# Rework of the kernel's tail: segment sums in two parts, last output step on its own PSUM bank, base addition shared between engines

A Trainium2 kernel in raw Bass, reviewed for correctness before it was run.

## The reference

~~~python
import numpy as np
import jax
import jax.numpy as jnp
def _softmax(x, axis=-1):
    return jax.nn.softmax(x, axis=axis)
def _gelu(x):
    return jax.nn.gelu(x, approximate=True)
def _silu(x):
    return jax.nn.silu(x)
def _sigmoid(x):
    return jax.nn.sigmoid(x)
def _layernorm(x, axis=-1, eps=1e-05):
    m = jnp.mean(x, axis=axis, keepdims=True)
    v = jnp.var(x, axis=axis, keepdims=True)
    return (x - m) / jnp.sqrt(v + eps)
def _scatter_add(tgt, idx, src, axis=0):
    return tgt.at[idx].add(src)
def _segment_sum(src, seg, n):
    return jax.ops.segment_sum(src, seg, n)
kernel_name = 'mk_gnn_ffn_d1_gnn_r8_46363d'
def setup_inputs(seed: int=0):
    np.random.seed(seed)
    _w = jnp.asarray
    def _rec_inputs():
        import jax
        import jax.numpy as jnp
        _gk = jax.random.key(seed)
        x = -0.0003713 + 1 * jax.random.normal(jax.random.fold_in(_gk, 1), (6250, 256), jnp.float32)
        src = jax.random.randint(jax.random.fold_in(_gk, 2), (100000,), 0, 6250, jnp.int32)
        dst = jnp.minimum((6250 * jax.random.uniform(jax.random.fold_in(_gk, 3), (100000,)) ** 2.0).astype(jnp.int32), 49999)
        _o = jnp.argsort(dst, stable=True)
        src = src[_o]
        dst = dst[_o]
        edge_weight = jax.random.uniform(jax.random.fold_in(_gk, 12), (100000,), jnp.float32, 0.0, 0.999998)
        return (x, src, dst, edge_weight)
    x, src, dst, edge_weight = _rec_inputs()
    def _L0_gnn_setup():
        import jax, jax.numpy as jnp
        import numpy as np
        N_NODES = 6250
        N_EDGES = 100000
        D_IN = 256
        D_OUT = 256
        key = jax.random.key(seed)
        k1, k2, k3, k4, k5 = jax.random.split(key, 5)
        inp = {'input': jax.random.normal(k1, (N_NODES, D_IN), dtype=jnp.float32), 'edge_index': jax.random.randint(k2, (2, N_EDGES), 0, N_NODES, dtype=jnp.int64), 'edge_attr': jax.random.uniform(k3, (N_EDGES,), dtype=jnp.float32), 'W_weight': jax.random.normal(k4, (D_OUT, D_IN), dtype=jnp.float32) / np.sqrt(D_IN), 'W_bias': jax.random.normal(k5, (D_OUT,), dtype=jnp.float32) * 0.01}
        return inp
    _L0_gnn_all = _L0_gnn_setup()
    _L0_gnn_in = {k: v for k, v in _L0_gnn_all.items() if k in ('W_weight', 'W_bias')}
    del _L0_gnn_all
    def _L0_ffn_setup():
        import jax, jax.numpy as jnp
        import numpy as np
        B, T, D, H, L = (16, 512, 256, 256, 2)
        def _lstm(x, W_ih, W_hh, b_ih, b_hh):
            x_proj = jnp.einsum('btd,gd->btg', x, W_ih) + b_ih + b_hh
            h0 = jnp.zeros((x.shape[0], W_hh.shape[1]), x.dtype)
            c0 = jnp.zeros_like(h0)
            def step(carry, xp):
                h, c = carry
                gates = xp + h @ W_hh.T
                i, f, g, o = jnp.split(gates, 4, axis=-1)
                c = jax.nn.sigmoid(f) * c + jax.nn.sigmoid(i) * jnp.tanh(g)
                h = jax.nn.sigmoid(o) * jnp.tanh(c)
                return ((h, c), h)
            _, hs = jax.lax.scan(step, (h0, c0), jnp.swapaxes(x_proj, 0, 1))
            return jnp.swapaxes(hs, 0, 1)
        key = jax.random.key(seed)
        ks = jax.random.split(key, 9)
        s = 1.0 / np.sqrt(H)
        u = lambda k, shape: jax.random.uniform(k, shape, jnp.float32, -s, s)
        return {'x': jax.random.normal(ks[0], (B, T, D), jnp.float32), 'W_ih': u(ks[1], (4 * H, D)), 'W_hh': u(ks[2], (4 * H, H)), 'b_ih': u(ks[3], (4 * H,)), 'b_hh': u(ks[4], (4 * H,)), 'W_lin': u(ks[5], (L, H)), 'b_lin': u(ks[6], (L,)), 'fw_att': jnp.full((1, H), 0.001, jnp.float32), 'bw_att': jnp.full((1, H), 0.001, jnp.float32)}
    _L0_ffn_all = _L0_ffn_setup()
    _L0_ffn_in = {k: v for k, v in _L0_ffn_all.items() if k in ('W_ih', 'W_hh', 'b_ih', 'b_hh', 'W_lin', 'b_lin', 'fw_att', 'bw_att')}
    del _L0_ffn_all
    return {'x': x, 'src': src, 'dst': dst, 'edge_weight': edge_weight, 'L0_gnn_W_weight': _L0_gnn_in['W_weight'], 'L0_gnn_W_bias': _L0_gnn_in['W_bias'], 'L0_ffn_W_ih': _L0_ffn_in['W_ih'], 'L0_ffn_W_hh': _L0_ffn_in['W_hh'], 'L0_ffn_b_ih': _L0_ffn_in['b_ih'], 'L0_ffn_b_hh': _L0_ffn_in['b_hh'], 'L0_ffn_W_lin': _L0_ffn_in['W_lin'], 'L0_ffn_b_lin': _L0_ffn_in['b_lin'], 'L0_ffn_fw_att': _L0_ffn_in['fw_att'], 'L0_ffn_bw_att': _L0_ffn_in['bw_att']}
def reference(x, src, dst, edge_weight, L0_gnn_W_weight, L0_gnn_W_bias, L0_ffn_W_ih, L0_ffn_W_hh, L0_ffn_b_ih, L0_ffn_b_hh, L0_ffn_W_lin, L0_ffn_b_lin, L0_ffn_fw_att, L0_ffn_bw_att):
    import jax
    import jax.numpy as jnp
    def _L0_gnn_ref(input, edge_index, edge_attr, W_weight, W_bias):
        import jax, jax.numpy as jnp
        import numpy as np
        N_NODES = 6250
        N_EDGES = 100000
        D_IN = 256
        D_OUT = 256
        support = jnp.einsum('ni,oi->no', input, W_weight) + W_bias
        row, col = (edge_index[0], edge_index[1])
        messages = support[col] * edge_attr[:, None]
        output = jax.ops.segment_sum(messages, row, num_segments=N_NODES)
        return output
    def _L0_ffn_ref(x, W_ih, W_hh, b_ih, b_hh, W_lin, b_lin, fw_att, bw_att):
        import jax, jax.numpy as jnp
        import numpy as np
        B, T, D, H, L = (16, 512, 256, 256, 2)
        def _lstm(x, W_ih, W_hh, b_ih, b_hh):
            x_proj = jnp.einsum('btd,gd->btg', x, W_ih) + b_ih + b_hh
            h0 = jnp.zeros((x.shape[0], W_hh.shape[1]), x.dtype)
            c0 = jnp.zeros_like(h0)
            def step(carry, xp):
                h, c = carry
                gates = xp + h @ W_hh.T
                i, f, g, o = jnp.split(gates, 4, axis=-1)
                c = jax.nn.sigmoid(f) * c + jax.nn.sigmoid(i) * jnp.tanh(g)
                h = jax.nn.sigmoid(o) * jnp.tanh(c)
                return ((h, c), h)
            _, hs = jax.lax.scan(step, (h0, c0), jnp.swapaxes(x_proj, 0, 1))
            return jnp.swapaxes(hs, 0, 1)
        lstm_out = _lstm(x, W_ih, W_hh, b_ih, b_hh)
        logits = jnp.einsum('bth,lh->btl', lstm_out, W_lin) + b_lin
        g = jax.lax.stop_gradient(jnp.argmax(logits, axis=-1).astype(lstm_out.dtype))[..., None]
        w = g * lstm_out
        inc = jnp.cumsum(w, axis=1)
        prefix = inc - w
        suffix = inc[:, -1:, :] - inc
        return 2.0 * lstm_out + prefix * fw_att + suffix * bw_att
    edge_index = jnp.stack([src, dst])
    x = x + _L0_gnn_ref(_layernorm(x, axis=-1), edge_index, edge_weight, L0_gnn_W_weight, L0_gnn_W_bias)
    x = x + _L0_ffn_ref(_layernorm(x, axis=-1)[None], L0_ffn_W_ih, L0_ffn_W_hh, L0_ffn_b_ih, L0_ffn_b_hh, L0_ffn_W_lin, L0_ffn_b_lin, L0_ffn_fw_att, L0_ffn_bw_att)[0]
    return x
_drawn_inputs = setup_inputs
def setup_inputs(seed=0):
    import zlib
    import numpy as np
    out = dict(_drawn_inputs(seed))
    spreads = {'L0_ffn_fw_att': (0.0010000000474974513, 0.6),
     'L0_ffn_bw_att': (0.0010000000474974513, 0.6)}
    factors = {'L0_ffn_W_hh': 2.759, 'L0_ffn_b_ih': 3.451, 'L0_ffn_b_hh': 3.178, 'L0_ffn_W_lin': 6.603}
    for name, (base, spread) in spreads.items():
        noise = np.random.default_rng([zlib.crc32(name.encode()), seed]).standard_normal(out[name].shape)
        drawn = base * np.exp(spread * noise) if base else spread * noise
        out[name] = jnp.asarray(drawn.astype(out[name].dtype))
    for name, factor in factors.items():
        out[name] = (out[name] * factor).astype(out[name].dtype)
    return out
~~~

## The kernel before

This version passed the check below.

Parts that the change does not touch are left out, as marked.

~~~python
from contextlib import ExitStack
import concourse.bass as bass
from concourse import mybir
N, D, E = 6250, 256, 100000
P = 128
G4 = 4 * D
H = D // 2
EP = 125
EC = E // EP
EMPTY = 64 * P
SEGS, SEGL = 125, 50
NB = SEGL
CC = 20
CHUNKS = EC // CC
SUPERS = CHUNKS // 2
PORTIONS = (10, 30)
BB = NB
RANKED = 8192
BLK = 32
GRP = 2
NPOS = GRP * BLK
SIDE = 5
TIL = tuple(-(-(EP * CC * n + NB * (P - 1)) // P) for n in PORTIONS)
TFROM = (0, TIL[0])
TILES = sum(TIL)
TMAX = max(TIL)
NBLK = tuple(t * P // BLK for t in TIL)
RROWS = tuple(-(-(n + GRP * P) // P) * P for n in NBLK)
RING = 16
HALF = 8
PACE = 12
WIDE = 2 * PACE
AHEAD = 4
HOTS = 8
PSR = 4
WARM = 64
FIFTIETH, FRACTION = 5243, 18
LEAD = WARM - SEGL
LAG = 3
XW = SEGS + 2
XC = 8 * XW
TOL = 2.0 ** -19
LEAVING = (0, 4, 12, 24, 37, NB)
PIECES = (0, 17, 34, NB)
STORED = 4
FORE, RANKING, MID, BESIDE = 8, 10, 12, 2
UNSCALED = 2 * STORED
GUESS = 0x5F3759DF
HALVES = TIL[1] // PACE
EPS = 1e-5
CLOSED = -1.0e4
def build(nc, A, out, slow_sweeps=SEGS, tol=TOL):
    f32, i32, u8 = mybir.dt.float32, mybir.dt.int32, mybir.dt.uint8
    u32 = mybir.dt.uint32
    bf16 = mybir.dt.bfloat16
    ALU = mybir.AluOpType
    ACT = mybir.ActivationFunctionType
    AX = mybir.AxisListType
    ds = bass.ds
    RMAX = bass.bass_isa.ReduceOp.max
    sup_d = nc.dram_tensor("support_scratch", [N, D], f32).ap()
    rec_d = [nc.dram_tensor(f"record_scratch{p}", [RROWS[p], 2 * BLK], f32).ap() for p in range(2)]
    xp_d = nc.dram_tensor("gate_input_scratch", [SEGL, P, XC], f32).ap()
    with ExitStack() as ctx:
        def sb(name, shape, dt=f32):
            return ctx.enter_context(nc.sbuf_tensor(name, shape, dt))
        def pb(name, shape, dt=f32):
            return ctx.enter_context(nc.psum_tensor(name, shape, dt))
        def sem(name):
            return ctx.enter_context(nc.semaphore(name))
# ... lines 71 to 164 left out
        HOMES = ((0, 25), (25, 35), (35, CHUNKS))
        ROWS = EP + 2
# ... lines 167 to 178 left out
        from_b, row_b = (at(flat_a, 2048 + i * SIDE * GRP * BB, P, SIDE, GRP, BB) for i in range(2))
        pack_i, low_i = (at(flat_a, 7296 + i * TMAX, P, TMAX, dt=i32) for i in range(2))
        act_if = at(flat_c, 4096, P, 2, 2, SEGS)
        prods = at(flat_c, 4600, P, 2, 2, SEGS)
        act_g = at(flat_c, 5100, P, 2, SEGS)
        c_s = at(flat_c, 5350, P, 2, 2, SEGS)
        act_o = at(flat_c, 5850, P, 2, SEGS)
        act_c = at(flat_c, 6100, P, 2, SEGS)
        h_s = at(flat_c, 6350, P, 2, 2, SEGS)
        start = at(flat_c, 6850, P, 2, 2, SEGS)
        gap = at(flat_c, 7350, P, 2, 2, SEGS - 1)
        back = [at(flat_c, 7850 + 130 * x, P, P + 1) for x in range(2)]
        run, diff, base, t_s, t_o, w_even, w_odd = (late[0:SEGS, i * D:(i + 1) * D] for i in range(7))
        total = base
        weighed = (w_even, w_odd)
        own = big_a[0:SEGS, :, :]
        x1 = big_b[0:SEGS, :, :]
        taken_in = [at(flat_c, 8192 + 1024 * q, P, 8, XW) for q in range(2)]
        gate_in = [pr[:, q, 0:XC].rearrange("p (c k) -> p c k", c=8) for q in range(2)]
        bank = [pb(f"bank{i}", [P, 512]) for i in range(8)]
        load_w = sem("load_weights")
        load_g = sem("load_gnn_weights")
        load_c = sem("load_constants")
        load_t = sem("load_tile_numbers")
        load_s = sem("load_sources")
# ... lines 204 to 269 left out
        small_r = sem("bias_and_logit_columns_taken")
        seeded = [sem(f"gates_seeded{x}") for x in range(2)]
        g_r = [sem(f"gates_ready{x}") for x in range(2)]
        a_if = [sem(f"act_i_f_done{x}") for x in range(2)]
        a_g = [sem(f"tanh_g_done{x}") for x in range(2)]
        a_o = [sem(f"act_o_done{x}") for x in range(2)]
        a_c = [sem(f"tanh_c_done{x}") for x in range(2)]
        p_r = [sem(f"state_products_ready{x}") for x in range(2)]
        c_r = [sem(f"c_ready{x}") for x in range(2)]
        h_r = [sem(f"h_ready{x}") for x in range(2)]
        back_r = sem("h_by_segment_in_psum")
        kept = sem("state_kept")
        begun = sem("output_constants_ready")
        anew = sem("sum_begun_anew")
        gate_r = sem("gate_ready")
        terms_r = sem("output_terms_ready")
        step_t = sem("output_products_ready")
        step_s = sem("output_sums_ready")
        run_s = sem("running_sum_extended")
        gapd = sem("gap_measured")
        gapa = sem("gap_over_all")
        flg = sem("flag_ready")
        o_v = sem("outputs_done")
        segt = sem("segment_totals_ready")
        segp = sem("segment_prefix_done")
        res = sem("result_ready")
        out_s = sem("result_stored")
        block = ctx.enter_context(nc.Block())
        STEPS = WARM + SEGL
        STORES = (len(LEAVING) - 1) * 32
        def homes(x, far):
            if far:
                return (bank[4][:, x * 2 * SEGS:(x + 1) * 2 * SEGS].rearrange("p (c k) -> p c k", c=2),
                        bank[5 + x][:, 0:SEGS])
            return act_if[:, x, :, :], act_o[:, x, :]
        SUPPORT_STORES = [32 * ((-(-NB // STORED) + 1 - q) // 2) for q in range(2)]
        def raw(t):
            return pr[0:SEGS, t // STORED % 2, t % STORED * D:(t % STORED + 1) * D]
        def scattered(m):
            return m * (GRP * 16)
        M0 = PORTIONS[0] // 2
        PARTS = ((0, 112), (112, SEGS))
        EARLY = FORE + RANKING + MID
        @block.sync
        def _(sp):
# ... lines 315 to 334 left out
            sp.dma_start(fw[:], A["fw"].partition_broadcast(P)).then_inc(load_w, 16)
            sp.dma_start(bw[:], A["bw"].partition_broadcast(P)).then_inc(load_w, 16)
            for i, name in enumerate(("b_ih", "b_hh", "w_lin")):
                sp.dma_start(rows_8[8 * i:min(8 * i + 8, 20), :], A[name].rearrange("(c p) -> c p", p=P)
# ... lines 339 to 374 left out
            def load_gate_input(u, l, q):
                if not isinstance(u, int) or u >= SEGL + 2:
                    for x in range(2):
                        sp.wait_ge(seeded[x], u - 1)
                row = l if isinstance(l, int) else sp.snap(l)
                sp.dma_start(taken_in[q].rearrange("p c k -> p (c k)"), xp_d[ds(row, 1), :, :].rearrange("o p n -> p (o n)")).then_inc(xp_l[q], 16)
            for q in range(2):
                sp.wait_ge(st2[q], 16 * (SEGL // 2 - 1))
                load_gate_input(SEGL + q, SEGL - LEAD + q, q)
            for q in range(2):
                store_gate_input(SEGL - 2 + q, SEGL - 2 + q - LEAD, q)
            for q in range(2):
                sp.wait_ge(st2[q], 16 * (SEGL // 2))
            with sp.Fori(SEGL // 2 + 1, WARM // 2) as it:
                for q in range(2):
                    load_gate_input(it * 2 + q, it * 2 + (q - LEAD), q)
            with sp.Fori(WARM // 2, STEPS // 2) as it:
                for q in range(2):
                    load_gate_input(it * 2 + q, it * 2 + (q - WARM), q)
            def store_result(nth):
                for i, (first, end) in enumerate(zip(LEAVING, LEAVING[1:])):
                    sp.wait_ge(res, nth * (len(LEAVING) - 1) + i + 1)
                    for a, b in PARTS:
                        sp.dma_start(out.rearrange("(k l) f -> k l f", l=SEGL)[a:b, first:end, :],
                                     own[a:b, first:end, :]).then_inc(out_s, 16)
            store_result(0)
            sp.wait_ge(flg, 1)
            ok = sp.value_load(flag[0:1, 0:1], min_val=0, max_val=1)
            with sp.If(ok == 0):
                with sp.Fori(0, SEGL // 2) as it:
                    for q in range(2):
                        store_gate_input(it * 2 + (SEGL + q), it * 2 + q, q)
                for q in range(2):
                    sp.wait_ge(st2[q], 16 * SEGL)
                with sp.Fori(0, slow_sweeps) as sweep:
                    with sp.Fori(0, SEGL // 2) as it:
                        for q in range(2):
                            load_gate_input(sweep * SEGL + it * 2 + (STEPS + q), it * 2 + q, q)
                store_result(1)
                sp.wait_ge(out_s, STORES * 2)
# ... lines 415 to 417 left out
        def _(pool):
            G = nc.gpsimd
            G.memset(nothing[:, 0:max(RROWS) // P * 2 * BLK], 0.0).then_inc(zeroed, 1)
            pool.wait_ge(rec_zero, 32)
            def add_blocks(p, m, q, rows):
# ... lines 423 to 470 left out
            def gather_place(it, q):
                pool.wait_ge(gst, it * 2 + (halves[0] + q + 1))
                pool.sem_inc(go, 1)
                for n in range(PACE):
                    s = q * PACE + n
                    pool.indirect_dma_start(
                        out=ring[:, s, :], out_offset=None, in_=sup_d,
                        in_offset=bass.IndirectOffsetOnAxis(ap=stg_g[:, q, n:n + 1], axis=0)).then_inc(gat2[s], 16)
            with pool.Fori(0, HALVES // 2) as it:
                for q in range(2):
                    gather_place(it, q)
            gather_place(HALVES // 2, 0)
            def output(j, n, q):
                w = weighed[q]
                pool.wait_ge(terms_r, n + 1)
                if not isinstance(n, int) or n > 0:
                    pool.wait_ge(o_v, n)
                G.tensor_tensor(t_s, run, diff, ALU.mult)
                G.tensor_tensor(t_o, w, bw[0:SEGS, :], ALU.mult).then_inc(step_t, 1)
                pool.wait_ge(step_t, n + 1)
                G.tensor_tensor(run, run, w, ALU.add).then_inc(run_s, 1)
                G.tensor_tensor(t_s, t_s, t_o, ALU.subtract).then_inc(step_s, 1)
                pool.wait_ge(step_s, n + 1)
                mine = own[:, ds(j, 1), :].rearrange("k l f -> k (l f)")
                G.tensor_tensor(mine, mine, t_s, ALU.add).then_inc(o_v, 1)
            pool.wait_ge(begun, 1)
            for q in range(2):
                output(q, q, q)
            with pool.Fori(1, SEGL // 2) as it:
                for q in range(2):
                    output(it * 2 + q, it * 2 + q, q)
            pool.wait_ge(gapd, 1)
            nc.gpsimd.partition_all_reduce(gall[:], gmax[:], P, RMAX).then_inc(gapa, 1)
            pool.wait_ge(flg, 1)
            ok = pool.value_load(flag[0:1, 0:1], min_val=0, max_val=1)
            with pool.If(ok == 0):
                with pool.Fori(0, slow_sweeps) as sweep:
                    with pool.Fori(0, SEGL // 2) as it:
                        for q in range(2):
                            output(it * 2 + q, sweep * SEGL + it * 2 + (SEGL + q), q)
        @block.scalar
        def _(act):
            act.wait_ge(load_c, 16)
            nc.scalar.copy(place_iota[:, 0:LEAD, :], iota[:, SEGL - LEAD:SEGL].rearrange("p (s o) -> p s o", o=1)
                           .broadcast_to([P, LEAD, CC]))
            nc.scalar.copy(place_iota[:, LEAD:NB, :], iota[:, 0:SEGL - LEAD].rearrange("p (s o) -> p s o", o=1)
                           .broadcast_to([P, SEGL - LEAD, CC])).then_inc(iota_r, 1)
            def copy_transposed(t, q, ready, used, out_ready, first=False, at_bank=0):
                act.wait_ge(ready, t + 1)
                if not first:
                    act.wait_ge(used, t - 1)
                nc.scalar.copy(xt[:, q, :, 0:SEGS], bank[at_bank][:, 0:2 * P].rearrange("p (k n) -> p k n", k=2)[
                    :, :, 0:SEGS]).then_inc(out_ready, 1)
            def copy_support(t):
                act.wait_ge(pj, t + 1)
                g = t // STORED
                if g >= 2 and t % STORED == 0:
                    act.wait_ge(st0[g % 2], 32 * (g // 2))
                if t < UNSCALED:
# ... lines 530 to 575 left out
            def take_input(j, q, x, free=None):
# ... lines 577 to 583 left out
                ins.then_inc(xe_r[x], 1)
            def copy_input(j, q, first=False):
                copy_transposed(j, q, xt_p2, pj2[1], xt_r2, first, 2)
            def seed_half(q, x, w, b, home):
                nc.scalar.copy(bank[b + x][:, 0:4 * SEGS].rearrange("p (c k) -> p c k", c=4),
                               home[q][:, 4 * x:4 * x + 4, w:w + SEGS]).then_inc(seeded[x], 1)
            def seed_loaded(u, pair, q, w):
                act.wait_ge(xp_l[q], pair * 16 - (SEGL // 2 * 16 - 16))
                for x in range(2):
                    act.wait_ge(a_o[x], u - 1)
                for x in range(2):
                    seed_half(q, x, w, 2 - 2 * q, taken_in)
            def gates(u, q, x, far, b=None):
# ... lines 597 to 601 left out
                nc.scalar.activation(act_g[:, x, :], g[:, 0:SEGS], ACT.Tanh).then_inc(a_g[x], 1)
                nc.scalar.activation(o_g, g[:, 3 * SEGS:4 * SEGS], ACT.Sigmoid).then_inc(a_o[x], 1)
            def tanh_c(u, q, x):
                act.wait_ge(c_r[x], u + 1)
                nc.scalar.activation(act_c[:, x, :], c_s[:, 1 - q, x, :], ACT.Tanh).then_inc(a_c[x], 1)
            def step(u, q, far=False, b=None):
                gates(u, q, 0, far, b)
                tanh_c(u, q, 0)
                gates(u, q, 1, far, b)
                tanh_c(u, q, 1)
            def take_and_seed(u, q, w):
                for x in range(2):
                    take_input(u, q, x, None if isinstance(u, int) and u < 2 else u - 1)
                    act.wait_ge(xe_r[x], u + 1)
                    if not isinstance(u, int) or u > 0:
                        act.wait_ge(a_o[x], u)
                    seed_half(q, x, w, 0, gate_in)
            def place(it, q, w=0, last=False):
                h = 2 * it + q if isinstance(it, int) else HALVES
                j, u = it * 2 + (q - LAG), it * 2 + (q - LAG - 1)
# ... lines 622 to 691 left out
        def _(dve):
# ... lines 693 to 697 left out
            V = nc.vector
# ... lines 699 to 754 left out
            first_b, row_d = (block_c[:, i, :] for i in range(2))
            V.tensor_tensor(cnt, run_c[:, 1:BB + 1], run_c[:, 0:BB], ALU.subtract).then_inc(cnt_r, 1)
            V.tensor_tensor(cum[:, 0:hb], cum[:, 0:hb], bank[0][0:CHUNKS, 0:hb], ALU.subtract)
            link(V.tensor_tensor(cum[:, hb:], cum[:, hb:], bank[1][0:CHUNKS, 0:hb], ALU.subtract))
# ... lines 759 to 763 left out
            link(V.tensor_tensor_scan(ends, tiles_f, tiles_f, 0.0, ALU.add, ALU.bypass))
            V.tensor_copy(pause[:, 0:1], ones[:, 0:1]).then_inc(ends_r, 1)
            link(V.tensor_tensor(runs_f, ends, tiles_f, ALU.subtract))
            link(V.scalar_tensor_tensor(wi, runs_f, float(P), bank[2][0:CHUNKS, 0:BB], ALU.mult, ALU.add))
# ... lines 768 to 830 left out
            dve.wait_ge(rank_t, 2 * CHUNKS)
            def numbers_of(first, end):
                a, b = first * CC, end * CC
                link(V.tensor_tensor(posf[:, a:b], posf[:, a:b], part_f[:, a:b], ALU.max))
# ... lines 835 to 842 left out
            def spread_blocks(i):
                m = i * SIDE
                V.tensor_tensor(
                    spread[:, m:m + SIDE, :, :].rearrange("p k x b -> p k (x b)"),
                    several(block_c[:].rearrange("p x b -> p (x b)"), SIDE),
                    firsts[:, m:m + SIDE, :].broadcast_to([CHUNKS, SIDE, 2 * BB]), ALU.mult).then_inc(spread_r, 1)
            spread_blocks(0)
            numbers_of(0, PORTIONS[0])
# ... lines 851 to 882 left out
            def copy_records(m):
# ... lines 884 to 886 left out
                V.tensor_copy(stg_r[:, m % 2, :, :].rearrange("p g (r v) -> p v g r", v=2),
                              bank[m % 2][:, 0:2 * NPOS].rearrange("p (v g r) -> p v g r", v=2, g=GRP)).then_inc(evac, 1)
            def unpack(p, first, end, nth, b):
                a = TFROM[p]
                dve.wait_ge(turned, nth)
                V.tensor_copy(w_of[:, a + first:a + end], bank[2 + b][:, 0:end - first])
                link(V.tensor_copy(pack_i[:, first:end], bank[b][:, 0:end - first]))
# ... lines 894 to 896 left out
                link(V.tensor_scalar(rows, w_of[:, a + first:a + end], 0.0, own_row[:], ALU.is_equal, ALU.mult))
                V.tensor_tensor(rows, rows, packed, ALU.max).then_inc(unpacked, 1)
                link(V.tensor_copy(src_of[:, a + first:a + end], low))
                dve.wait_ge(unpacked, nth)
            def unpack_all(p):
                unpack(p, 0, P, 2 * p + 1, 1)
# ... lines 903 to 968 left out
            def moments_of(j, q, row):
                dve.wait_ge(added, PSR + TILES if isinstance(j, int) and j >= SEGL else j * PACE + (
                    PSR + TFROM[1] + LAG * PACE))
                moments_at(j, q, row)
# ... lines 973 to 983 left out
            def spread_of(j, q):
                scaled_to(j, 1)
                every, even, odd = stat(q)
                V.tensor_tensor(sums[0:SEGS, q:q + 1], even, odd, ALU.subtract).then_inc(ln2, 1)
            def square_of(j, q):
                scaled_to(j, 3)
# ... lines 990 to 1020 left out
            def normalise_place(j, q, row):
# ... lines 1022 to 1024 left out
                V.tensor_scalar(xn[0:SEGS, q:q + 1, :], x1[:, ds(row, 1), :], mean[0:SEGS, q:q + 1],
                                rstd[0:SEGS, q:q + 1], ALU.subtract, ALU.mult).then_inc(xn_r2, 1)
            def products(u, q, x, far=False):
                i_f, o_g = homes(x, far)
                kept_c = i_f[:, 1, :] if far else prods[:, x, 1, :]
# ... lines 1030 to 1032 left out
                V.tensor_tensor(prods[:, x, 0, :], i_f[:, 0, :], act_g[:, x, :], ALU.mult).then_inc(p_r[x], 1)
            def state(u, q, x, far=False):
                i_f, o_g = homes(x, far)
                kept_c = i_f[:, 1, :] if far else prods[:, x, 1, :]
                dve.wait_ge(p_r[x], u + 1)
                V.tensor_tensor(c_s[:, 1 - q, x, :], kept_c, prods[:, x, 0, :], ALU.add).then_inc(c_r[x], 1)
            def hidden(u, q, x, far=False):
                i_f, o_g = homes(x, far)
                dve.wait_ge(a_c[x], u + 1)
                V.tensor_tensor(h_s[:, 1 - q, x, :], o_g, act_c[:, x, :], ALU.mult).then_inc(h_r[x], 1)
            def chain(u, q, far=False):
                for x in range(2):
                    products(u, q, x, far)
# ... lines 1046 to 1125 left out
            dve.wait_ge(added, PSR + TFROM[1])
            V.memset(h_s[:, 0, 0, :], 0.0).then_inc(h_r[0], 1)
            V.memset(h_s[:, 0, 1, :], 0.0).then_inc(h_r[1], 1)
            V.memset(c_s[:, 0, :, :], 0.0)
            for t in range(AHEAD):
# ... lines 1131 to 1148 left out
            def terms(n, j, q):
                dve.wait_ge(back_r, n + 1)
                if not isinstance(n, int) or n >= 2:
                    dve.wait_ge(o_v, n - 1)
                h = bank[7][0:SEGS, 0:2 * (P + 1)].rearrange("k (x f) -> k x f", x=2)[:, :, 0:P]
                V.tensor_scalar(gate[:, q:q + 1], bank[7][0:SEGS, P:P + 1], b_gap[:, 0:1], None, ALU.is_gt
                                ).then_inc(gate_r, 1)
                V.scalar_tensor_tensor(own[:, ds(j, 1), :].rearrange("k l (x f) -> k (l x) f", x=2), h, 2.0,
                                       x1[:, ds(j, 1), :].rearrange("k l (x f) -> k (l x) f", x=2), ALU.mult, ALU.add)
                dve.wait_ge(gate_r, n + 1)
                V.tensor_scalar(weighed[q].rearrange("k (x f) -> k x f", x=2), h, gate[:, q:q + 1], None, ALU.mult
                                ).then_inc(terms_r, 1)
            def last_terms(n, j, q):
                dve.wait_ge(back_r, n + 1)
                dve.wait_ge(run_s, n)
                h = bank[7][0:SEGS, 0:2 * (P + 1)].rearrange("k (x f) -> k x f", x=2)[:, :, 0:P]
                V.tensor_scalar(gate[:, q:q + 1], bank[7][0:SEGS, P:P + 1], b_gap[:, 0:1], None, ALU.is_gt
                                ).then_inc(gate_r, 1)
                dve.wait_ge(gate_r, n + 1)
                V.scalar_tensor_tensor(total.rearrange("k (x f) -> k x f", x=2), h, gate[:, q:q + 1],
                                       run.rearrange("k (x f) -> k x f", x=2), ALU.mult, ALU.add).then_inc(segt, 1)
                dve.wait_ge(o_v, n - 1)
                V.scalar_tensor_tensor(own[:, ds(j, 1), :].rearrange("k l (x f) -> k (l x) f", x=2), h, 2.0,
                                       x1[:, ds(j, 1), :].rearrange("k l (x f) -> k (l x) f", x=2), ALU.mult, ALU.add)
                V.tensor_scalar(weighed[q].rearrange("k (x f) -> k x f", x=2), h, gate[:, q:q + 1], None, ALU.mult
                                ).then_inc(terms_r, 1)
            V.tensor_tensor(diff, fw[0:SEGS, :], bw[0:SEGS, :], ALU.subtract)
            V.memset(run, 0.0).then_inc(begun, 1)
            V.tensor_tensor(b_gap[:], b_lin[:, 0:1], b_lin[:, 1:2], ALU.subtract)
            V.tensor_copy(back[0][:, 0:P], ident)
            V.tensor_copy(back[1][:, 1:P + 1], ident)
            V.tensor_tensor(back[0][:, P:P + 1], cols_8[:, 18:19], cols_8[:, 16:17], ALU.subtract)
            V.tensor_tensor(back[1][:, 0:1], cols_8[:, 19:20], cols_8[:, 17:18], ALU.subtract).then_inc(anew, 1)
            with dve.Fori(SEGL // 2, WARM // 2) as it:
                for q in range(2):
                    chain(it * 2 + q, q)
            dve.wait_ge(h_r[1], WARM + 1)
            V.tensor_copy(start[:, 0, :, :], h_s[:, 0, :, :])
            V.tensor_copy(start[:, 1, :, :], c_s[:, 0, :, :])
            chain(WARM, 0, True)
            chain(WARM + 1, 1, True)
            terms(0, 0, 0)
            with dve.Fori(1, SEGL // 2) as it:
                chain(it * 2 + WARM, 0, True)
                terms(it * 2 - 1, it * 2 - 1, 1)
                chain(it * 2 + (WARM + 1), 1, True)
                terms(it * 2, it * 2, 0)
            dve.wait_ge(h_r[1], STEPS + 1)
            last_terms(SEGL - 1, SEGL - 1, 1)
            V.tensor_tensor(gap[:, 0, :, :], h_s[:, 0, :, 0:SEGS - 1], start[:, 0, :, 1:SEGS], ALU.subtract)
            link(V.tensor_tensor(gap[:, 1, :, :], c_s[:, 0, :, 0:SEGS - 1], start[:, 1, :, 1:SEGS], ALU.subtract))
            link(V.tensor_reduce(gmax[:], gap.rearrange("p s x k -> p (s x k)"), AX.X, ALU.max,
                                 apply_absolute_value=True))
            V.tensor_tensor(gmax[:], gmax[:], behind[:], ALU.max).then_inc(gapd, 1)
            def finish(nth, outputs):
                dve.wait_ge(segp, nth + 1)
                dve.wait_ge(o_v, outputs - 1)
                link(V.tensor_tensor(base, bank[5][0:SEGS, D:2 * D], bw[0:SEGS, :], ALU.mult))
                link(V.tensor_tensor(w_even, bank[5][0:SEGS, 0:D], diff, ALU.mult))
                link(V.tensor_tensor(base, base, w_even, ALU.add))
                for i, (first, end) in enumerate(zip(LEAVING, LEAVING[1:])):
                    if end == NB:
                        dve.wait_ge(o_v, outputs)
                    part_o = own[:, first:end, :]
                    V.tensor_tensor(part_o, part_o, base.rearrange("k (o f) -> k o f", o=1).broadcast_to(
                        [SEGS, end - first, D]), ALU.add).then_inc(res, 1)
            finish(0, SEGL)
            dve.wait_ge(gapa, 1)
            V.tensor_scalar(flag[:], gall[0:1, :], tol, None, ALU.is_le).then_inc(flg, 1)
            dve.wait_ge(flg, 1)
            ok = dve.value_load(flag[0:1, 0:1], min_val=0, max_val=1)
            with dve.If(ok == 0):
                dve.wait_ge(out_s, STORES)
                dve.sem_inc(dgo, 1)
                with dve.Fori(0, SEGL // 2) as it:
                    for q in range(2):
                        j, row = it * 2 + (SEGL + q), it * 2 + q
                        moments_at(j, q, row)
                        mean_of(j, q)
# ... lines 1228 to 1238 left out
                with dve.Fori(0, slow_sweeps) as sweep:
                    u0, n0 = sweep * SEGL + STEPS, sweep * SEGL + SEGL
                    dve.wait_ge(o_v, n0)
                    dve.wait_ge(h_r[1], u0 + (sweep + 1))
                    V.tensor_copy(gap[:, 0, :, :], h_s[:, 0, :, 0:SEGS - 1])
                    V.tensor_copy(gap[:, 1, :, :], c_s[:, 0, :, 0:SEGS - 1]).then_inc(kept, 1)
                    dve.wait_ge(kept, sweep + 1)
                    V.memset(run, 0.0)
                    V.memset(h_s[:, 0, :, 0:1], 0.0)
                    V.memset(c_s[:, 0, :, 0:1], 0.0)
                    V.tensor_copy(c_s[:, 0, :, 1:SEGS], gap[:, 1, :, :])
                    for x in range(2):
                        V.tensor_copy(h_s[:, 0, x, 1:SEGS], gap[:, 0, x, :]).then_inc(h_r[x], 1)
                    dve.wait_ge(h_r[1], u0 + (sweep + 2))
                    chain(u0, 0, True)
                    chain(u0 + 1, 1, True)
                    terms(n0, 0, 0)
                    dve.sem_inc(dgo, 1)
                    with dve.Fori(1, SEGL // 2) as it:
                        u, n = sweep * SEGL + it * 2 + STEPS, sweep * SEGL + it * 2 + SEGL
                        chain(u, 0, True)
                        terms(n - 1, it * 2 - 1, 1)
                        chain(u + 1, 1, True)
                        terms(n, it * 2, 0)
                    terms(n0 + (SEGL - 1), SEGL - 1, 1)
                dve.wait_ge(o_v, SEGL * (slow_sweeps + 1))
                V.tensor_copy(total, run).then_inc(segt, 1)
                finish(1, SEGL * (slow_sweeps + 1))
        @block.tensor
        def _(pe):
            mm = nc.tensor.matmul
            hb = BB * CC // 2
            for k in range(CHUNKS):
                if k % SIDE == 0:
                    pe.wait_ge(masked, k // SIDE + 1)
                if k == CHUNKS - SIDE:
                    pe.wait_ge(load_g, 32)
                    for i in range(2):
                        ins = mm(bank[7][:, 0:D], ones, w_gnn[:, i, :], start=i == 0, stop=i == 1)
                    ins.then_inc(w_mean, 1)
                m = mask(k, 1).rearrange("p k b c -> p (k b c)")
                for y in range(2):
                    ins = mm(bank[y][0:CHUNKS, 0:hb], band[0:EP, CHUNKS - 1 - k:2 * CHUNKS - 1 - k],
                             m[:, y * hb:(y + 1) * hb], start=k == 0, stop=k == CHUNKS - 1)
            ins.then_inc(counted, 1)
# ... lines 1284 to 1310 left out
            mm(bank[2][0:CHUNKS, 2 * P:2 * P + BB], both, cnt, start=True, stop=True)
            mm(bank[2][0:CHUNKS, 3 * P:3 * P + BB], half, cnt, start=True, stop=True).then_inc(runs, 1)
            support(0)
            pe.wait_ge(ends_r, 1)
            mm(bank[3][0:NB, 0:2], ends[:, 0:NB], leader, start=True, stop=True).then_inc(ends_t, 1)
            for t in range(1, FORE - 2):
                support(t)
            pe.wait_ge(ge_done, 1)
            mm(bank[2][0:1, 0:512], turn[:], tile_ge[:, 0:512], start=True, stop=True)
            mm(bank[3][0:1, 0:TILES - 512], turn[:], tile_ge[:, 512:TILES], start=True, stop=True).then_inc(table_s, 1)
            for t in range(FORE - 2, FORE):
                support(t)
# ... lines 1323 to 1336 left out
            pe.wait_ge(table_t, 1)
            pe.wait_ge(digits, 16 * 2 * len(HOMES))
            for k in range(CHUNKS):
                ranks(k)
# ... lines 1341 to 1375 left out
            for i in range(1, SUPERS // SIDE):
                blocks_of(i)
            def tile(t, s, nth):
                pe.wait_ge(oh_r, t + 1)
                pe.wait_ge(gat[s % RING], nth * 16)
                pe.wait_ge(added, t + 1)
                mm(bank[4 + s % PSR][0:SEGS, 0:D], oneh[:, s % HOTS, 0:SEGS], ring[:, s % RING, :], start=True, stop=True
# ... lines 1383 to 1405 left out
            for s in range(whole * RING, TIL[0]):
                tile(s, s, s // RING + 1)
            def place_tile(i, s, nth):
                pe.wait_ge(oh_r, i + (TFROM[1] + 1))
                pe.wait_ge(gat2[s], nth * 16)
                pe.wait_ge(added, i + (TFROM[1] + 1))
                mm(bank[4 + s % PSR][0:SEGS, 0:D], oneh[:, s % HOTS, 0:SEGS], ring[:, s, :], start=True, stop=True
                   ).then_inc(prod, 1)
            def turn_input(j, q, first=False):
                pe.wait_ge(xn_r2, j + 1)
                if not first:
# ... lines 1417 to 1522 left out
            recur(SEGL - 1, 1, 0, 0)
            def turn_back(n, q):
                if not isinstance(n, int) or n > 0:
                    pe.wait_ge(terms_r, n)
                mm(bank[7][0:SEGS, 0:P + 1], h_s[:, q, 0, :], back[0], start=True, stop=True)
                mm(bank[7][0:SEGS, P:2 * P + 1], h_s[:, q, 1, :], back[1], start=False, stop=True,
                   skip_group_check=True).then_inc(back_r, 1)
            with pe.Fori(SEGL // 2, WARM // 2) as it:
                for q in range(2):
                    recur(it * 2 + q, q)
            pe.wait_ge(anew, 1)
            recur(WARM, 0)
            recur(WARM + 1, 1)
            turn_back(0, 1)
            with pe.Fori(1, SEGL // 2) as it:
                recur(it * 2 + WARM, 0)
                turn_back(it * 2 - 1, 0)
                recur(it * 2 + (WARM + 1), 1)
                turn_back(it * 2, 1)
            for x in range(2):
                pe.wait_ge(h_r[x], STEPS + 1)
            turn_back(SEGL - 1, 0)
            def prefix(nth):
                pe.wait_ge(segt, nth + 1)
                mm(bank[5][0:SEGS, 0:D], before[0:SEGS, 0:SEGS], total, start=True, stop=True)
                mm(bank[5][0:SEGS, D:2 * D], ones[0:SEGS, 0:SEGS], total, start=True, stop=True).then_inc(segp, 1)
            prefix(0)
            pe.wait_ge(flg, 1)
            ok = pe.value_load(flag[0:1, 0:1], min_val=0, max_val=1)
            with pe.If(ok == 0):
                with pe.Fori(0, SEGL // 2) as it:
                    for q in range(2):
                        turn_input(it * 2 + (SEGL + q), q)
                        for x in range(2):
                            project_input(it * 2 + (SEGL + q), q, x, range(4))
                with pe.Fori(0, slow_sweeps) as sweep:
                    u0, n0 = sweep * SEGL + STEPS, sweep * SEGL + SEGL
                    recur(u0, 0, sweep + 1)
                    recur(u0 + 1, 1, sweep + 1)
                    turn_back(n0, 1)
                    pe.sem_inc(pgo, 1)
                    with pe.Fori(1, SEGL // 2) as it:
                        u, n = sweep * SEGL + it * 2 + STEPS, sweep * SEGL + it * 2 + SEGL
                        recur(u, 0, sweep + 1)
                        turn_back(n - 1, 0)
                        recur(u + 1, 1, sweep + 1)
                        turn_back(n, 1)
                    for x in range(2):
                        pe.wait_ge(h_r[x], u0 + (sweep + SEGL + 2))
                    turn_back(n0 + (SEGL - 1), 0)
                prefix(1)
def kernel(**inputs):
    import numpy as np
    import concourse.bacc as bacc
    from concourse.bass_utils import run_bass_kernel_spmd as run
    def gates_first(a):
        parts = a.reshape(4, 2, H, *a.shape[1:])
        return parts[[2, 0, 1, 3]].swapaxes(0, 1).reshape(a.shape)
    def edges(name, empty):
        laid = np.full(EP * EC, empty, a[name].dtype)
        laid[:E] = a[name]
        return laid
    a = {k: np.asarray(val) for k, val in inputs.items()}
    consts = np.zeros((5, P, P), np.float32)
    consts[0] = np.eye(P)
    consts[1] = np.arange(P)[None, :]
    consts[2] = np.triu(np.ones((P, P)), 1)
    consts[3] = np.eye(P, k=1)
    consts[4] = 1.0
# ... lines 1592 to 1602 left out
    aps = {k[3:]: nc.dram_tensor(k, val.shape, mybir.dt.from_np(val.dtype), kind="ExternalInput").ap()
           for k, val in arrays.items()}
    out = nc.dram_tensor("out", (N, D), mybir.dt.float32, kind="ExternalOutput").ap()
# ... lines 1606 to 1609 left out
~~~

## The change

The tail after the last recurrent step is a serial chain, and the change shortens it. The cross-segment sums over the first 48 steps are multiplied early into bank 3, and only the last two steps' contribution is accumulated afterwards. The last step's hidden state is turned into bank 2, so it need not wait for bank 7. The vector engine then adds the per-segment base from PSUM to rows 0 to 41, while GpSimd finishes rows 42 to 49. Stores leave in the order in which rows are expected to be ready, and the gap test moves in between.

~~~diff
--- before.py
+++ after.py
@@ -39,9 +39,10 @@
 LAG = 3
 XW = SEGS + 2
 XC = 8 * XW
 TOL = 2.0 ** -19
-LEAVING = (0, 4, 12, 24, 37, NB)
+LEAVING = (0, 4, 12, 24, 33, 42, NB)
+SENT = (0, 1, 2, 5, 3, 4)
 PIECES = (0, 17, 34, NB)
 STORED = 4
 FORE, RANKING, MID, BESIDE = 8, 10, 12, 2
 UNSCALED = 2 * STORED
@@ -187,9 +188,9 @@
         h_s = at(flat_c, 6350, P, 2, 2, SEGS)
         start = at(flat_c, 6850, P, 2, 2, SEGS)
         gap = at(flat_c, 7350, P, 2, 2, SEGS - 1)
         back = [at(flat_c, 7850 + 130 * x, P, P + 1) for x in range(2)]
-        run, diff, base, t_s, t_o, w_even, w_odd = (late[0:SEGS, i * D:(i + 1) * D] for i in range(7))
+        run, diff, base, t_s, t_o, w_even, w_odd, before_part = (late[0:SEGS, i * D:(i + 1) * D] for i in range(8))
         total = base
         weighed = (w_even, w_odd)
         own = big_a[0:SEGS, :, :]
         x1 = big_b[0:SEGS, :, :]
@@ -278,8 +279,9 @@
         c_r = [sem(f"c_ready{x}") for x in range(2)]
         h_r = [sem(f"h_ready{x}") for x in range(2)]
         back_r = sem("h_by_segment_in_psum")
         kept = sem("state_kept")
+        apart = sem("states_subtracted")
         begun = sem("output_constants_ready")
         anew = sem("sum_begun_anew")
         gate_r = sem("gate_ready")
         terms_r = sem("output_terms_ready")
@@ -292,11 +294,16 @@
         o_v = sem("outputs_done")
         segt = sem("segment_totals_ready")
         segp = sem("segment_prefix_done")
         res = sem("result_ready")
+        res_last = sem("last_rows_ready")
+        base_m = sem("segment_base_in_psum")
+        base_c = sem("segment_base_copied")
         out_s = sem("result_stored")
         block = ctx.enter_context(nc.Block())
         STEPS = WARM + SEGL
+        WHOLE_BASE = bank[6][0:SEGS, D:2 * D]
+        LAST_ROWS = len(LEAVING) - 2
         STORES = (len(LEAVING) - 1) * 32
         def homes(x, far):
             if far:
                 return (bank[4][:, x * 2 * SEGS:(x + 1) * 2 * SEGS].rearrange("p (c k) -> p c k", c=2),
@@ -391,10 +398,14 @@
             with sp.Fori(WARM // 2, STEPS // 2) as it:
                 for q in range(2):
                     load_gate_input(it * 2 + q, it * 2 + (q - WARM), q)
             def store_result(nth):
-                for i, (first, end) in enumerate(zip(LEAVING, LEAVING[1:])):
-                    sp.wait_ge(res, nth * (len(LEAVING) - 1) + i + 1)
+                for i in SENT:
+                    first, end = LEAVING[i], LEAVING[i + 1]
+                    if i == LAST_ROWS:
+                        sp.wait_ge(res_last, nth + 1)
+                    else:
+                        sp.wait_ge(res, nth * LAST_ROWS + i + 1)
                     for a, b in PARTS:
                         sp.dma_start(out.rearrange("(k l) f -> k l f", l=SEGL)[a:b, first:end, :],
                                      own[a:b, first:end, :]).then_inc(out_s, 16)
             store_result(0)
@@ -479,27 +490,39 @@
             with pool.Fori(0, HALVES // 2) as it:
                 for q in range(2):
                     gather_place(it, q)
             gather_place(HALVES // 2, 0)
-            def output(j, n, q):
+            def output(j, n, q, extend=True):
                 w = weighed[q]
                 pool.wait_ge(terms_r, n + 1)
                 if not isinstance(n, int) or n > 0:
                     pool.wait_ge(o_v, n)
                 G.tensor_tensor(t_s, run, diff, ALU.mult)
                 G.tensor_tensor(t_o, w, bw[0:SEGS, :], ALU.mult).then_inc(step_t, 1)
                 pool.wait_ge(step_t, n + 1)
-                G.tensor_tensor(run, run, w, ALU.add).then_inc(run_s, 1)
+                if isinstance(n, int) and n == SEGL - 2:
+                    pool.wait_ge(segp, 1)
+                if extend:
+                    G.tensor_tensor(run, run, w, ALU.add).then_inc(run_s, 1)
                 G.tensor_tensor(t_s, t_s, t_o, ALU.subtract).then_inc(step_s, 1)
                 pool.wait_ge(step_s, n + 1)
                 mine = own[:, ds(j, 1), :].rearrange("k l f -> k (l f)")
                 G.tensor_tensor(mine, mine, t_s, ALU.add).then_inc(o_v, 1)
             pool.wait_ge(begun, 1)
             for q in range(2):
                 output(q, q, q)
-            with pool.Fori(1, SEGL // 2) as it:
+            with pool.Fori(1, SEGL // 2 - 1) as it:
                 for q in range(2):
                     output(it * 2 + q, it * 2 + q, q)
+            output(SEGL - 2, SEGL - 2, 0)
+            output(SEGL - 1, SEGL - 1, 1, False)
+            def finish_last_rows(nth, outputs):
+                pool.wait_ge(base_c, nth + 1)
+                pool.wait_ge(o_v, outputs)
+                rows_left = own[:, LEAVING[-2]:NB, :]
+                G.tensor_tensor(rows_left, rows_left, base.rearrange("k (o f) -> k o f", o=1).broadcast_to(
+                    [SEGS, NB - LEAVING[-2], D]), ALU.add).then_inc(res_last, 1)
+            finish_last_rows(0, SEGL)
             pool.wait_ge(gapd, 1)
             nc.gpsimd.partition_all_reduce(gall[:], gmax[:], P, RMAX).then_inc(gapa, 1)
             pool.wait_ge(flg, 1)
             ok = pool.value_load(flag[0:1, 0:1], min_val=0, max_val=1)
@@ -507,8 +530,9 @@
                 with pool.Fori(0, slow_sweeps) as sweep:
                     with pool.Fori(0, SEGL // 2) as it:
                         for q in range(2):
                             output(it * 2 + q, sweep * SEGL + it * 2 + (SEGL + q), q)
+                finish_last_rows(1, SEGL * (slow_sweeps + 1))
         @block.scalar
         def _(act):
             act.wait_ge(load_c, 16)
             nc.scalar.copy(place_iota[:, 0:LEAD, :], iota[:, SEGL - LEAD:SEGL].rearrange("p (s o) -> p s o", o=1)
@@ -1159,18 +1183,19 @@
                 V.tensor_scalar(weighed[q].rearrange("k (x f) -> k x f", x=2), h, gate[:, q:q + 1], None, ALU.mult
                                 ).then_inc(terms_r, 1)
             def last_terms(n, j, q):
                 dve.wait_ge(back_r, n + 1)
-                dve.wait_ge(run_s, n)
-                h = bank[7][0:SEGS, 0:2 * (P + 1)].rearrange("k (x f) -> k x f", x=2)[:, :, 0:P]
-                V.tensor_scalar(gate[:, q:q + 1], bank[7][0:SEGS, P:P + 1], b_gap[:, 0:1], None, ALU.is_gt
+                h = bank[2][0:SEGS, 0:2 * (P + 1)].rearrange("k (x f) -> k x f", x=2)[:, :, 0:P]
+                V.tensor_scalar(gate[:, q:q + 1], bank[2][0:SEGS, P:P + 1], b_gap[:, 0:1], None, ALU.is_gt
                                 ).then_inc(gate_r, 1)
                 dve.wait_ge(gate_r, n + 1)
+                dve.wait_ge(terms_r, n)
                 V.scalar_tensor_tensor(total.rearrange("k (x f) -> k x f", x=2), h, gate[:, q:q + 1],
-                                       run.rearrange("k (x f) -> k x f", x=2), ALU.mult, ALU.add).then_inc(segt, 1)
-                dve.wait_ge(o_v, n - 1)
+                                       weighed[1 - q].rearrange("k (x f) -> k x f", x=2), ALU.mult, ALU.add
+                                       ).then_inc(segt, 1)
                 V.scalar_tensor_tensor(own[:, ds(j, 1), :].rearrange("k l (x f) -> k (l x) f", x=2), h, 2.0,
                                        x1[:, ds(j, 1), :].rearrange("k l (x f) -> k (l x) f", x=2), ALU.mult, ALU.add)
+                dve.wait_ge(o_v, n - 1)
                 V.tensor_scalar(weighed[q].rearrange("k (x f) -> k x f", x=2), h, gate[:, q:q + 1], None, ALU.mult
                                 ).then_inc(terms_r, 1)
             V.tensor_tensor(diff, fw[0:SEGS, :], bw[0:SEGS, :], ALU.subtract)
             V.memset(run, 0.0).then_inc(begun, 1)
@@ -1195,25 +1220,31 @@
                 terms(it * 2, it * 2, 0)
             dve.wait_ge(h_r[1], STEPS + 1)
             last_terms(SEGL - 1, SEGL - 1, 1)
             V.tensor_tensor(gap[:, 0, :, :], h_s[:, 0, :, 0:SEGS - 1], start[:, 0, :, 1:SEGS], ALU.subtract)
-            link(V.tensor_tensor(gap[:, 1, :, :], c_s[:, 0, :, 0:SEGS - 1], start[:, 1, :, 1:SEGS], ALU.subtract))
-            link(V.tensor_reduce(gmax[:], gap.rearrange("p s x k -> p (s x k)"), AX.X, ALU.max,
-                                 apply_absolute_value=True))
-            V.tensor_tensor(gmax[:], gmax[:], behind[:], ALU.max).then_inc(gapd, 1)
-            def finish(nth, outputs):
-                dve.wait_ge(segp, nth + 1)
-                dve.wait_ge(o_v, outputs - 1)
-                link(V.tensor_tensor(base, bank[5][0:SEGS, D:2 * D], bw[0:SEGS, :], ALU.mult))
-                link(V.tensor_tensor(w_even, bank[5][0:SEGS, 0:D], diff, ALU.mult))
-                link(V.tensor_tensor(base, base, w_even, ALU.add))
-                for i, (first, end) in enumerate(zip(LEAVING, LEAVING[1:])):
-                    if end == NB:
-                        dve.wait_ge(o_v, outputs)
+            V.tensor_tensor(gap[:, 1, :, :], c_s[:, 0, :, 0:SEGS - 1], start[:, 1, :, 1:SEGS], ALU.subtract
+                            ).then_inc(apart, 1)
+            def largest_gap():
+                dve.wait_ge(apart, 1)
+                link(V.tensor_reduce(gmax[:], gap.rearrange("p s x k -> p (s x k)"), AX.X, ALU.max,
+                                     apply_absolute_value=True))
+                V.tensor_tensor(gmax[:], gmax[:], behind[:], ALU.max).then_inc(gapd, 1)
+            def finish(nth, outputs, sums_in):
+                dve.wait_ge(segp, nth + 2)
+                dve.wait_ge(o_v, outputs - (NB - LEAVING[-2]))
+                V.tensor_tensor(before_part, sums_in[0:SEGS, 0:D], diff, ALU.mult)
+                link(V.tensor_tensor(base, sums_in[0:SEGS, D:2 * D], bw[0:SEGS, :], ALU.mult))
+                V.tensor_tensor(WHOLE_BASE, base, before_part, ALU.add).then_inc(base_m, 1)
+                dve.wait_ge(base_m, nth + 1)
+                for i, (first, end) in enumerate(zip(LEAVING[:-1], LEAVING[1:-1])):
                     part_o = own[:, first:end, :]
-                    V.tensor_tensor(part_o, part_o, base.rearrange("k (o f) -> k o f", o=1).broadcast_to(
+                    V.tensor_tensor(part_o, part_o, WHOLE_BASE.rearrange("k (o f) -> k o f", o=1).broadcast_to(
                         [SEGS, end - first, D]), ALU.add).then_inc(res, 1)
-            finish(0, SEGL)
+                    if i == 0:
+                        V.tensor_tensor(base, base, before_part, ALU.add).then_inc(base_c, 1)
+                    if nth == 0 and i == 2:
+                        largest_gap()
+            finish(0, SEGL, bank[3])
             dve.wait_ge(gapa, 1)
             V.tensor_scalar(flag[:], gall[0:1, :], tol, None, ALU.is_le).then_inc(flg, 1)
             dve.wait_ge(flg, 1)
             ok = dve.value_load(flag[0:1, 0:1], min_val=0, max_val=1)
@@ -1262,9 +1293,9 @@
                         terms(n, it * 2, 0)
                     terms(n0 + (SEGL - 1), SEGL - 1, 1)
                 dve.wait_ge(o_v, SEGL * (slow_sweeps + 1))
                 V.tensor_copy(total, run).then_inc(segt, 1)
-                finish(1, SEGL * (slow_sweeps + 1))
+                finish(1, SEGL * (slow_sweeps + 1), bank[5])
         @block.tensor
         def _(pe):
             mm = nc.tensor.matmul
             hb = BB * CC // 2
@@ -1538,16 +1569,23 @@
                 recur(it * 2 + WARM, 0)
                 turn_back(it * 2 - 1, 0)
                 recur(it * 2 + (WARM + 1), 1)
                 turn_back(it * 2, 1)
+            pe.wait_ge(run_s, SEGL - 2)
+            pe.wait_ge(a_o[1], STEPS - 1)
+            earlier_segments, all_segments = before[0:SEGS, 0:SEGS], ones[0:SEGS, 0:SEGS]
+            sums_before, sums_all = bank[3][0:SEGS, 0:D], bank[3][0:SEGS, D:2 * D]
+            mm(sums_before, earlier_segments, run, start=True, stop=True)
+            pe.wait_ge(a_o[0], STEPS - 1)
             for x in range(2):
                 pe.wait_ge(h_r[x], STEPS + 1)
-            turn_back(SEGL - 1, 0)
-            def prefix(nth):
-                pe.wait_ge(segt, nth + 1)
-                mm(bank[5][0:SEGS, 0:D], before[0:SEGS, 0:SEGS], total, start=True, stop=True)
-                mm(bank[5][0:SEGS, D:2 * D], ones[0:SEGS, 0:SEGS], total, start=True, stop=True).then_inc(segp, 1)
-            prefix(0)
+            mm(bank[2][0:SEGS, 0:P + 1], h_s[:, 0, 0, :], back[0], start=True, stop=True)
+            mm(bank[2][0:SEGS, P:2 * P + 1], h_s[:, 0, 1, :], back[1], start=False, stop=True,
+               skip_group_check=True).then_inc(back_r, 1)
+            mm(sums_all, all_segments, run, start=False, stop=True, skip_group_check=True).then_inc(segp, 1)
+            pe.wait_ge(segt, 1)
+            mm(sums_before, earlier_segments, total, start=False, stop=True, skip_group_check=True)
+            mm(sums_all, all_segments, total, start=False, stop=True, skip_group_check=True).then_inc(segp, 1)
             pe.wait_ge(flg, 1)
             ok = pe.value_load(flag[0:1, 0:1], min_val=0, max_val=1)
             with pe.If(ok == 0):
                 with pe.Fori(0, SEGL // 2) as it:
@@ -1569,9 +1607,11 @@
                         turn_back(n, 1)
                     for x in range(2):
                         pe.wait_ge(h_r[x], u0 + (sweep + SEGL + 2))
                     turn_back(n0 + (SEGL - 1), 0)
-                prefix(1)
+                pe.wait_ge(segt, 2)
+                mm(bank[5][0:SEGS, 0:D], earlier_segments, total, start=True, stop=True)
+                mm(bank[5][0:SEGS, D:2 * D], all_segments, total, start=True, stop=True).then_inc(segp, 1)
 def kernel(**inputs):
     import numpy as np
     import concourse.bacc as bacc
     from concourse.bass_utils import run_bass_kernel_spmd as run
~~~

## The check

The check is the build for the chip, then a run in the instruction-level simulator with its race detector on. The run must end, and the outputs must be finite and agree with the reference within bounds. The ways it can end:

A. it passes
B. a data race: two accesses to the same memory (SBUF, PSUM or DRAM) that nothing orders, a PSUM bank conflict among them
C. a semaphore race: a wait that different increments can meet, or an increment or clear that is not ordered with a wait and can change what the wait sees
D. deadlock or hang: instructions wait on each other for ever, whether the build finds the cycle, the simulator stops, or the run times out
E. NaN or inf turns up in an output or on the way
F. wrong values: finite, but they differ from the reference by more than the check allows
G. a read of memory that was never written or still holds another tile's data, or an access out of bounds
H. the build refuses the kernel: no space, an operand or instruction that the hardware rules do not allow, or a check of the builder such as low-precision accumulation
I. the chip stops the program with an error

## The review, before the run

**`run`, GpSimd against PE.** PE reads `run` after `pe.wait_ge(run_s, SEGL - 2)`. `run_s` reaches 48 when output 47 has extended the sum. The next writer is output 48, which stops at `pool.wait_ge(segp, 1)`; that increment sits on `mm(sums_all, all_segments, run, ...)`, the last PE read of `run`. Output 49 only reads `run` (`extend=False`). Fori 1..23 covers n = 2..47, so all 50 outputs run once.

**Sum split.** `run` holds w0..w47. `total` is h·gate + `weighed[1 - q]`, that is w49 + w48. `dve.wait_ge(terms_r, n)` with n = 49 covers the write of w48. Output 49 uses w0..w48 as its prefix. The algebra agrees with the old tail.

**Cycle hunt.** Output 48 needs `segp` 1, which needs `run_s` 48 and both `h_r` at STEPS+1. The last chain runs before terms(48), which needs `back_r` 49 and `o_v` 47. `last_terms` needs `o_v` 48, which output 47 supplies. `segt` needs `back_r` 50: 49 calls of `turn_back` plus the bank 2 pair. GpSimd's last rows need `base_c`, raised before DVE waits for `gapa`. No cycle.

**Banks 2 and 3.** `seed_half(q, x, w, 2 - 2 * q, taken_in)` puts even steps in banks 2 and 3 and odd steps in 0 and 1. Step 112 is the last user of 2 and 3. `a_o[x]` is 113 when its last gate read ends, and PE waits for STEPS-1 = 113 on x=1 before bank 3 and on x=0 before bank 2. Step 113 stays in 0 and 1. The body of `gates` is not visible, but it must read where the seeds went.

**Written bits.** `sums_before` with `start=True` clears all of bank 3 over four quadrants (the Trainium skill, "PSUM — Partial Sum Buffer"). `sums_all` with `start=False` therefore overwrites columns 256–511, and both `total` products accumulate. Bank 2 repeats the old bank 7 pattern, with column 128 summed from both halves. The slow path later seeds bank 2, where columns past 256 now have clear bits. However, its input transposes already use bank 2 (`copy_transposed(..., 2)`), so that path had to cope before; it runs only if `gall` exceeds `tol`.

**`base` / `total`.** PE reads it before `segp` 2; DVE overwrites it after `dve.wait_ge(segp, nth + 2)`. `WHOLE_BASE` is formed before the in-place add that raises `base_c`, and GpSimd reads the SBUF copy, never PSUM. In the slow path, GpSimd's earlier read precedes its later `o_v` increments.

**`WHOLE_BASE`.** It occupies bank 6, columns 256–511. ACT's last write to that bank (o gate, x=1) precedes the hidden step DVE has finished. DVE writes all of it before reading, with `base_m` waited. Each DVE add has one PSUM input.

**`own` rows.** DVE takes 0..41 after `o_v` ≥ 42; GpSimd takes 42..49 after `o_v` ≥ 50. The ranges are disjoint. Moving the row 49 write ahead of the `o_v` wait is safe: output 49 touches that row only after `terms_r` 50, raised later on DVE. The wait still guards `weighed[1]`.

**Counts.** `res` rises by 5 per finish and `LAST_ROWS` is 5; `res_last`, `base_m` and `base_c` rise by 1 per finish. Stores: 6 pieces × 32 = 192 = `STORES`. `segp` ends at 2, or 3 in the slow path, matching `nth + 2`. `segt` matches 1 and 2.

**Gap.** `apart` covers both subtractions in DVE order, and `link` covers the reduce. `gapd` precedes the all-reduce.

**Least trusted place.** `before_part = late[0:SEGS, 7*D:8*D]` takes an eighth slice of a buffer whose declaration is not shown. If `late` held only 1792 columns the build would refuse it; if the slice overlapped a live buffer it could race or give wrong values. The declaration is unchanged, and a view over a larger dead buffer is likely. It is also written before it is read. Four more semaphores should fit.

A 87%, B 4%, C 1%, D 2%, E 1%, F 2%, G 1%, H 2%, I 0%.

Forecast: A

## The result

The version passed the check. It also gave the right result on a Trainium2 chip.

## Which parts matter

Each of these was run through the same check:

- the change without its part at lines 491 to 511 (from `G.tensor_tensor(run, run, w, ALU.add).then_inc(run_s, 1)`) of the kernel before: failed with a data race ("RaceCondition: Single-core race (core 0) / WRITE(listed) without proper synchronization with prior op READ(listed) which is PE instruction #4899, but this WRITE is only synchronized with PE instructions through #4895. / Prior Instruction I-9041 :  PE Matmult out=[dt.float32@bank3_set+256:[[512, 125], [1, 256]]] in=[dt.float32@listed_set:[[2643, 125], [1, 256]], dt.float32@consts_sb_set+512:[[640, 125], [1, 125]]] start_tensor_calc=False stop_tensor_calc=True tile_size=(128, 128) tile_position=(0, 0)  update:S[segment_prefix_done]++1")

## Why

The check passed and the chip result was right, so what follows says why the risky places hold. One run with a part left out bears on the first of them.

**`run` between GpSimd and PE.** PE reads `run` while the output steps are still going. It starts after `pe.wait_ge(run_s, SEGL - 2)`, when `run` holds w0 to w47.

The next write is the extension in output 48. In front of it stand the lines `if isinstance(n, int) and n == SEGL - 2:` and `pool.wait_ge(segp, 1)`. The first `segp` increment sits on `mm(sums_all, all_segments, run, ...)`, PE's last read of `run`.

With old lines 491 to 511 left unchanged, that wait is gone. The run then failed with "WRITE(listed) without proper synchronization with prior op READ(listed) which is PE instruction #4899". The matmul it names writes `bank3_set+256` and ends in `S[segment_prefix_done]++1`. Its moving operand is `listed_set` with no offset. That fits `run`, the first slice of `late`, and not `total`, two slices further on.

The numbers also fit output 48. Suppose only matmuls are counted. The one that raises `back_r` to 49 is then followed by `sums_before`, the two bank 2 products and `sums_all`: four instructions, from #4895 to #4899. Output 48's chain through `terms_r` reaches only that `back_r` 49. This count is an inference.

Had the write landed before a product read `run`, w48 would have entered that sum twice, since `total` carries w48 and w49. The values of that version were not shown.

**The split sum.** `last_terms` adds `weighed[1 - q]` after `dve.wait_ge(terms_r, n)`, with n = 49. The terms call for n = 48 raised `terms_r` to 49. PE's reads of `run` end before output 48 extends it, so each term enters the sums once. Output 49 runs with `extend` False, as nothing printed uses a sum extended by w49: the slow branch sets `run` to zero first.

**Banks 2 and 3.** `seed_half(q, x, w, 2 - 2 * q, taken_in)` puts even steps in banks 2 and 3. Step 112 is the last even step, and its final gate read raises `a_o[x]` to 113, which is `STEPS - 1`. PE waits for that on x = 1 before it writes bank 3 and on x = 0 before bank 2. The last `turn_back` in the loop, issued on PE before these waits, already reads step 112's hidden state, which DVE forms after those gate reads. The waits may therefore repeat an order that PE already has; no version without them was run.

**Accumulation.** `sums_before` opens bank 3 with `start=True`. By the Trainium skill's "PSUM — Partial Sum Buffer", this clears the written-bits of the whole bank over the quadrants it writes. The first `sums_all` with `start=False` therefore overwrites, and the two `total` products add. A second `start=True` for `sums_all` would have cleared the bits of `sums_before`, and its later product would have replaced the partial sum (not run).

**`base` and the rows.** In `finish`, DVE overwrites `total`, which is `base`, only after `dve.wait_ge(segp, nth + 2)`, when PE has read it. GpSimd reads the SBUF copy after `base_c`. DVE adds rows 0 to 41 after `o_v` reaches 42, and GpSimd adds rows 42 to 49 after 50, so the rows are disjoint.

**Not settled.** The left-out part removed the wait, the `extend` test, the split loop and `finish_last_rows` together, so the wait alone was not tested. The message as printed does not name the writing instruction. No run above shows that the branch `ok == 0` was taken, or that the change is faster.

## On a chip

The chip run shown gave the right result, so for that run nothing a simulator pass leaves open turned into an error. The Trainium skill's "PSUM — Partial Sum Buffer" says the written-bits persist between kernels and that colliding reads near the edge of the overlap can be wrong without an error, so one good run does not cover every starting state or timing. Nothing shown says whether the slow branch, which seeds bank 2 after the new products, ran on the chip.

## The review in hindsight

The forecast was right, and the deciding step is its first paragraph. It followed `run` from `pe.wait_ge(run_s, SEGL - 2)` to the next writer, "output 48, which stops at `pool.wait_ge(segp, 1)`", and placed the increment on PE's last read of `run`. The run with that part left out failed on that matmul's read.

It named `late` as the least trusted place because the declaration is not printed. The passing check answers that doubt for the paths it ran. The tool message agrees: it shows `listed_set` with rows of 2643 elements, and `run` at its start, so eight slices of 256 end at 2048.

One step stays thinner than it reads. On the slow path the review saw that bank 2 has clear bits past the turned columns. It closed this with "so that path had to cope before", an inference from `copy_transposed(..., 2)` and not a trace of the matmuls that set those bits again. The lines needed are left out above, and the passing result does not test the point unless the slow branch ran, which is not shown.

## What to carry to other kernels

When a matmul starts to read an accumulator early, while another engine is still extending it, find the next write after the early read and the semaphore raised by the last such read. Here the version without that part failed the race check on that very read. When two groups on disjoint columns but the same partitions of one PSUM bank are open together, check that no matmul after the first one issued there uses `start=True`, because on the chip a second one clears the first group's bits without any error.
